# Expert-phase tensor queue: the waits ahead of the QKV matmuls on PSUM bank 1 are reworked

A Trainium2 kernel in raw Bass, reviewed for correctness before it was run.

## The reference

~~~python
import numpy as np
import jax
import jax.numpy as jnp
def _softmax(x, axis=-1):
    return jax.nn.softmax(x, axis=axis)
def _gelu(x):
    return jax.nn.gelu(x, approximate=True)
def _silu(x):
    return jax.nn.silu(x)
def _sigmoid(x):
    return jax.nn.sigmoid(x)
def _layernorm(x, axis=-1, eps=1e-05):
    m = jnp.mean(x, axis=axis, keepdims=True)
    v = jnp.var(x, axis=axis, keepdims=True)
    return (x - m) / jnp.sqrt(v + eps)
def _scatter_add(tgt, idx, src, axis=0):
    return tgt.at[idx].add(src)
def _segment_sum(src, seg, n):
    return jax.ops.segment_sum(src, seg, n)
kernel_name = 'mk_prb_d1_jaxref_r4_11a083'
def setup_inputs(seed: int=0):
    np.random.seed(seed)
    _w = jnp.asarray
    def _L0_attn_setup():
        import jax, jax.numpy as jnp
        import numpy as np
        import math
        D = 256
        CHUNK = 64
        B = 4
        S = 1024
        def _layernorm(x, g, b, eps=1e-05):
            mu = jnp.mean(x, axis=-1, keepdims=True)
            var = jnp.mean((x - mu) ** 2, axis=-1, keepdims=True)
            return (x - mu) * jax.lax.rsqrt(var + eps) * g + b
        key = jax.random.key(seed)
        ks = jax.random.split(key, 8)
        lin = lambda k: jax.random.normal(k, (D, D), jnp.float32) * 0.02
        return {'x': jax.random.normal(ks[0], (B, S, D), jnp.float32), 'Wk': lin(ks[1]), 'bk': jnp.zeros((D,), jnp.float32), 'Wv': lin(ks[2]), 'bv': jnp.zeros((D,), jnp.float32), 'Wq': lin(ks[3]), 'bq': jnp.zeros((D,), jnp.float32), 'Wkp': lin(ks[4]), 'bkp': jnp.zeros((D,), jnp.float32), 'Wqp': lin(ks[5]), 'bqp': jnp.zeros((D,), jnp.float32), 'phase_scale': jnp.ones((D,), jnp.float32) * math.pi, 'ln_g': jnp.ones((D,), jnp.float32), 'ln_b': jnp.zeros((D,), jnp.float32), 'Wo': lin(ks[6]), 'bo': jnp.zeros((D,), jnp.float32)}
    _L0_attn_in = _L0_attn_setup()
    def _L0_ffn_setup():
        import math
        import jax, jax.numpy as jnp
        import numpy as np
        E = 8
        H = 256
        HP = 128
        SPARSITY = 8
        N_ROTATE = 64
        ROPE_BASE = 10000.0
        def _rope(x, pos):
            half = N_ROTATE // 2
            inv_freq = 1.0 / ROPE_BASE ** (jnp.arange(half, dtype=jnp.float32) * 2.0 / N_ROTATE)
            ang = pos.astype(jnp.float32)[..., None] * inv_freq
            sin, cos = (jnp.sin(ang), jnp.cos(ang))
            x1, x2 = (x[..., :half], x[..., half:])
            return jnp.concatenate([x1 * cos - x2 * sin, x2 * cos + x1 * sin], axis=-1)
        key = jax.random.key(seed)
        k1, k2, k3, k4 = jax.random.split(key, 4)
        B, T = (4, 2048)
        X = jax.random.normal(k1, (B, T, H), dtype=jnp.float32)
        Wr = jax.random.uniform(k2, (E, H), minval=-1 / math.sqrt(H), maxval=1 / math.sqrt(H), dtype=jnp.float32)
        bq = 1 / math.sqrt(3 * HP)
        Wqkv = jax.random.uniform(k3, (E, H, 3 * HP), minval=-bq, maxval=bq, dtype=jnp.float32)
        bo = 1 / math.sqrt(H * E)
        Wo = jax.random.uniform(k4, (E, HP, H), minval=-bo, maxval=bo, dtype=jnp.float32)
        return {'X': X, 'Wr': Wr, 'Wqkv': Wqkv, 'Wo': Wo}
    _L0_ffn_in = _L0_ffn_setup()
    _d = {'L0_attn_x': _L0_attn_in['x'], 'L0_attn_Wk': _L0_attn_in['Wk'], 'L0_attn_bk': _L0_attn_in['bk'], 'L0_attn_Wv': _L0_attn_in['Wv'], 'L0_attn_bv': _L0_attn_in['bv'], 'L0_attn_Wq': _L0_attn_in['Wq'], 'L0_attn_bq': _L0_attn_in['bq'], 'L0_attn_Wkp': _L0_attn_in['Wkp'], 'L0_attn_bkp': _L0_attn_in['bkp'], 'L0_attn_Wqp': _L0_attn_in['Wqp'], 'L0_attn_bqp': _L0_attn_in['bqp'], 'L0_attn_phase_scale': _L0_attn_in['phase_scale'], 'L0_attn_ln_g': _L0_attn_in['ln_g'], 'L0_attn_ln_b': _L0_attn_in['ln_b'], 'L0_attn_Wo': _L0_attn_in['Wo'], 'L0_attn_bo': _L0_attn_in['bo'], 'L0_ffn_Wr': _L0_ffn_in['Wr'], 'L0_ffn_Wqkv': _L0_ffn_in['Wqkv'], 'L0_ffn_Wo': _L0_ffn_in['Wo']}
    _x0 = _d['L0_attn_x']
    _d['L0_attn_x'] = jax.random.normal(jax.random.fold_in(jax.random.key(seed), 1), (16, 1024, 256), dtype=_x0.dtype)
    del _x0
    return _d
def reference(L0_attn_x, L0_attn_Wk, L0_attn_bk, L0_attn_Wv, L0_attn_bv, L0_attn_Wq, L0_attn_bq, L0_attn_Wkp, L0_attn_bkp, L0_attn_Wqp, L0_attn_bqp, L0_attn_phase_scale, L0_attn_ln_g, L0_attn_ln_b, L0_attn_Wo, L0_attn_bo, L0_ffn_Wr, L0_ffn_Wqkv, L0_ffn_Wo):
    def _L0_attn_ref(x, Wk, bk, Wv, bv, Wq, bq, Wkp, bkp, Wqp, bqp, phase_scale, ln_g, ln_b, Wo, bo):
        import jax, jax.numpy as jnp
        import numpy as np
        import math
        D = 256
        CHUNK = 64
        B = 4
        S = 1024
        def _layernorm(x, g, b, eps=1e-05):
            mu = jnp.mean(x, axis=-1, keepdims=True)
            var = jnp.mean((x - mu) ** 2, axis=-1, keepdims=True)
            return (x - mu) * jax.lax.rsqrt(var + eps) * g + b
        batch, seq_len, dim = x.shape
        key = jnp.einsum('bsd,ed->bse', x, Wk) + bk
        value = jnp.einsum('bsd,ed->bse', x, Wv) + bv
        query = jnp.einsum('bsd,ed->bse', x, Wq) + bq
        key_phase = jnp.tanh(jnp.einsum('bsd,ed->bse', key, Wkp) + bkp) * phase_scale
        query_phase = jnp.tanh(jnp.einsum('bsd,ed->bse', query, Wqp) + bqp) * phase_scale
        bound_real = value * jnp.cos(key_phase)
        bound_imag = value * jnp.sin(key_phase)
        pad_len = -seq_len % CHUNK
        if pad_len > 0:
            pad = ((0, 0), (0, pad_len), (0, 0))
            bound_real = jnp.pad(bound_real, pad)
            bound_imag = jnp.pad(bound_imag, pad)
            query_phase = jnp.pad(query_phase, pad)
        padded_len = seq_len + pad_len
        nc = padded_len // CHUNK
        br = bound_real.reshape(batch, nc, CHUNK, dim)
        bi = bound_imag.reshape(batch, nc, CHUNK, dim)
        qp = query_phase.reshape(batch, nc, CHUNK, dim)
        mem_real = jnp.cumsum(br, axis=2)
        mem_imag = jnp.cumsum(bi, axis=2)
        retrieved = mem_real * jnp.cos(qp) + mem_imag * jnp.sin(qp)
        retrieved = retrieved.reshape(batch, padded_len, dim)[:, :seq_len]
        retrieved = retrieved / math.sqrt(dim)
        out = jnp.einsum('bsd,ed->bse', _layernorm(retrieved, ln_g, ln_b), Wo) + bo
        return x + out
    def _L0_ffn_ref(X, Wr, Wqkv, Wo):
        import math
        import jax, jax.numpy as jnp
        import numpy as np
        E = 8
        H = 256
        HP = 128
        SPARSITY = 8
        N_ROTATE = 64
        ROPE_BASE = 10000.0
        def _rope(x, pos):
            half = N_ROTATE // 2
            inv_freq = 1.0 / ROPE_BASE ** (jnp.arange(half, dtype=jnp.float32) * 2.0 / N_ROTATE)
            ang = pos.astype(jnp.float32)[..., None] * inv_freq
            sin, cos = (jnp.sin(ang), jnp.cos(ang))
            x1, x2 = (x[..., :half], x[..., half:])
            return jnp.concatenate([x1 * cos - x2 * sin, x2 * cos + x1 * sin], axis=-1)
        B, T, _ = X.shape
        k = min(max(T // SPARSITY, 2), T)
        logits = jax.nn.sigmoid(jnp.einsum('bth,eh->bte', X, Wr))
        topk_vals, topk_I = jax.lax.top_k(logits.transpose(0, 2, 1), k)
        idx_flat = topk_I.reshape(B, E * k)
        Xg = jnp.take_along_axis(X, idx_flat[:, :, None], axis=1).reshape(B, E, k, H)
        QKV = jnp.einsum('beki,eij->bekj', Xg, Wqkv)
        Q, K, V = jnp.split(QKV, 3, axis=-1)
        Q = jnp.concatenate([_rope(Q[..., :N_ROTATE], topk_I), Q[..., N_ROTATE:]], axis=-1)
        K = jnp.concatenate([_rope(K[..., :N_ROTATE], topk_I), K[..., N_ROTATE:]], axis=-1)
        M = topk_I[..., :, None] >= topk_I[..., None, :]
        scores = jnp.einsum('bekd,bemd->bekm', Q, K) / math.sqrt(HP)
        scores = jnp.where(M, scores, -jnp.inf)
        A = jax.nn.softmax(scores, axis=-1)
        AV = jnp.einsum('bekm,bemd->bekd', A, V)
        AV = AV * topk_vals[..., None]
        Xpre = jnp.einsum('bekj,eji->beki', AV, Wo)
        out = jnp.zeros((B, T, H), dtype=X.dtype)
        out = out.at[jnp.arange(B)[:, None], idx_flat].add(Xpre.reshape(B, E * k, H))
        return out
    x = L0_attn_x
    xn = _layernorm(x, axis=-1)
    x = x + _L0_attn_ref(xn, L0_attn_Wk, L0_attn_bk, L0_attn_Wv, L0_attn_bv, L0_attn_Wq, L0_attn_bq, L0_attn_Wkp, L0_attn_bkp, L0_attn_Wqp, L0_attn_bqp, L0_attn_phase_scale, L0_attn_ln_g, L0_attn_ln_b, L0_attn_Wo, L0_attn_bo) + _L0_ffn_ref(xn, L0_ffn_Wr, L0_ffn_Wqkv, L0_ffn_Wo)
    return x
_drawn_inputs = setup_inputs
def setup_inputs(seed=0):
    import zlib
    import numpy as np
    out = dict(_drawn_inputs(seed))
    spreads = {'L0_attn_bk': (0.0, 0.8),
     'L0_attn_bv': (0.0, 0.1),
     'L0_attn_bq': (0.0, 0.8),
     'L0_attn_bkp': (0.0, 0.293),
     'L0_attn_bqp': (0.0, 0.1),
     'L0_attn_phase_scale': (3.1415927410125732, 0.6),
     'L0_attn_ln_g': (1.0, 0.6),
     'L0_attn_ln_b': (0.0, 0.483),
     'L0_attn_bo': (0.0, 0.372)}
    factors = {'L0_ffn_Wr': 8.0, 'L0_ffn_Wqkv': 8.0, 'L0_ffn_Wo': 8.0, 'L0_attn_Wk': 3.387}
    for name, (base, spread) in spreads.items():
        noise = np.random.default_rng([zlib.crc32(name.encode()), seed]).standard_normal(out[name].shape)
        drawn = base * np.exp(spread * noise) if base else spread * noise
        out[name] = jnp.asarray(drawn.astype(out[name].dtype))
    for name, factor in factors.items():
        out[name] = (out[name] * factor).astype(out[name].dtype)
    return out
~~~

## The kernel before

This version failed with a data race:

~~~text
PsumBankConflict: PSUM bank conflict (core 0): Activation READ(bank1) and the earlier PE WRITE(bank1) both use PSUM bank 1, partitions 0-31, and nothing orders them: the earlier instruction is PE instruction #2107 and engine Activation is only synchronized with PE instructions through #2099. Two engines may not access one 2048-byte PSUM bank within the same 32-partition quadrant at the same time, reads included and whether or not their bytes overlap (here partitions 0-127 on PE and 0-127 on Activation): the bank is one single-ported RAM per partition and the hardware does not arbitrate. On trn2 the NEFF runs to completion and NRT reports TRAINIUM_NC_ERROR_TYPE_PSUM_COLLISION (NRT_EXEC_COMPLETED_WITH_ERR, code 1004), a colliding read can return corrupted data and a colliding Activation or DVE write is mostly dropped; measured for every pairing of a PE write, an Activation read or write and a DVE read or write in one block, clean across quadrants and across banks. Order the two with a semaphore wait, or put them on different banks. (neuron-cc's scheduler fences such pairs, in a pass concourse does not run; Tile serializes the accesses to each PSUM bank.)
Prior Instruction I-1580 :  PE Matmult out=[dt.float32@bank1_set:[[512, 128], [1, 386]]] in=[dt.float32r@xn_split_set+772:[[4096, 128], [1, 386]], dt.float32r@w_split_set+640:[[3072, 128], [1, 128]]] start_tensor_calc=False stop_tensor_calc=True tile_size=(128, 128) tile_position=(0, 0)  update:S[qkv_mm]++1
[cut]
~~~

Parts that the change does not touch are left out, as marked.

~~~python
from contextlib import ExitStack
import numpy as np
import concourse.bass as bass
import concourse.mybir as mybir
F32 = mybir.dt.float32
F32R = mybir.dt.float32r
BF16 = mybir.dt.bfloat16
I32 = mybir.dt.int32
I16 = mybir.dt.int16
U32 = mybir.dt.uint32
ALU = mybir.AluOpType
ACT = mybir.ActivationFunctionType
AX = mybir.AxisListType
P = 128
NB, SEQ, D = 16, 1024, 256
NTOK = NB * SEQ
CH = 64
FC = D // P
HALF = 512
TPH = HALF // P
TPB = SEQ // P
UNITS = NB * (SEQ // HALF) * FC
PAIRS = UNITS - 4
HALVES = UNITS // 2
E, HP, ROT = 8, 128, 64
RH = ROT // 2
K = SEQ // 8
GROW = D + 3 * RH
QW = 3 * HP + 2
EPS = 1e-5
TWO_PI = float(2 * np.pi)
ROUND = float(1.5 * 2 ** 23)
MASKED = -1e30
SCALE = float(HP) ** -0.5
EXPERT_UNITS = NB * E
def build(nc, x, Wk, bk, Wv, bv, Wq, bq, Wkp, bkp, Wqp, bqp, phase_scale, ln_g, ln_b, Wo, bo, Wr, Wqkv, Wfo,
          rope, out):
    with ExitStack() as ctx:
        def sb(name, shape, dt=F32):
            return ctx.enter_context(nc.sbuf_tensor(name, shape, dt))
        def sem(name):
            return ctx.enter_context(nc.semaphore(name))
        xn_rows = nc.dram_tensor("xn_rows", [NTOK, GROW], F32, kind="Internal").ap()
        logit_rows = nc.dram_tensor("logit_rows", [2, NB, E, SEQ], F32, kind="Internal").ap()
# ... lines 45 to 108 left out
        picked = sb("picked", [P, K])
        row_base = sb("row_base", [P, EXPERT_UNITS], I32)
        row_ids = sb("row_ids", [P, EXPERT_UNITS], I32)
        w_fo = x_sb[:, 0].rearrange("p t d -> p (t d)").rearrange("p (e d) -> p e d", e=E)
        trig_flat = trig[:, :, :, :, :].rearrange("p s c n t -> p (s c n t)")
# ... lines 114 to 133 left out
        ps = [ctx.enter_context(nc.psum_tensor(f"bank{i}", [P, 512], F32)) for i in range(8)]
# ... lines 135 to 152 left out
            "k_mm", "q_mm", "v_mm", "tanh_done", "whole_done", "frac_done", "abs_done", "trig_done", "bound_done",
            "memory_done", "turned_done", "retr_done", "square_done", "proj_mm", "proj_done", "msq_done",
            "var_done", "var2e_done", "rstd2_done", "final_done", "base1_done", "base_done")]
        lg_in, exp_done, gate_step, top_step, ids_mm, ids_done, row_base_set, wr_col_done = [sem(n) for n in (
            "lg_in", "exp_done", "gate_step", "top_step", "ids_mm", "ids_done", "row_base_set",
            "wr_col_done")]
        gathered = [sem(f"gathered{i}") for i in range(8)]
        scattered = [sem(f"scattered{i}") for i in range(4)]
        (ids_in_set, ids_out_set, xg_mm, xg_hi_done, xg_lo_done, wx_hi_done, wx_lo_done, qkv_mm, turn_done, rope_done, qkv_done,
         gate_done, qkt_mm, qkt_done, score_mm, max_done, prob_done, probt_mm, probt_done, av_mm,
         av_done, xp_mm, denom_done, scale_done, xp_done) = [sem(n) for n in (
            "ids_in_set", "ids_out_set", "xg_mm", "xg_hi_done", "xg_lo_done", "wx_hi_done", "wx_lo_done", "qkv_mm", "turn_done", "rope_done",
            "qkv_done", "gate_done", "qkt_mm", "qkt_done", "score_mm", "max_done", "prob_done",
            "probt_mm", "probt_done", "av_mm", "av_done", "xp_mm", "denom_done", "scale_done", "xp_done")]
        block = ctx.enter_context(nc.Block())
        def wait(eng, s, count):
            if not isinstance(count, int) or count > 0:
                eng.wait_ge(s, count)
        def settle(eng, passed):
            eng.sem_inc(passed, 1)
        def run_steps(eng, step, begin=-4):
            for s in range(begin, 8):
                step(s // 8, s % 8, s)
            with eng.Fori(1, UNITS // 8 - 1) as k:
                for m in range(8):
                    step(k, m, None)
            for s in range(UNITS - 8, UNITS + 7):
                step(s // 8, s % 8, s)
        def has(s, lo, hi):
            return s is None or lo <= s < hi
        def run_expert_steps(eng, step):
            for i in range(-5, 8):
                step(i // 8, i % 8, i)
            with eng.Fori(1, EXPERT_UNITS // 8 - 2) as k:
                for m in range(8):
                    step(k, m, None)
            for i in range(EXPERT_UNITS - 16, EXPERT_UNITS + 3):
                step(i // 8, i % 8, i)
        x_tiles = x.rearrange("b (t p) d -> b p t d", p=P)
        out_tiles = out.rearrange("b (t p) d -> b p t d", p=P)
        out_rows = out.rearrange("b t d -> (b t) d")
        xn_tiles = xn_rows.rearrange("(b t p) d -> b p t d", b=NB, p=P)
        @block.sync
        def _(sp):
            def load_x(b, slot, i):
                sp.dma_start(x_sb[:, slot, 2 * i:2 * i + 2], x_tiles[b][:, 2 * i:2 * i + 2]
                             ).then_inc(x_in[slot][i], 16)
            for n, w in enumerate((Wk, Wq, Wkp, Wqp, Wv, Wo)):
                sp.dma_start(w_nat[:, n], w.rearrange("(a p) d -> p a d", p=P)).then_inc(w_in, 16)
            for n, v in enumerate((bk, bq, bkp, bqp, bv, phase_scale, ln_g, ln_b)):
                sp.dma_start(vec_rows[2 * n:2 * n + 2, :], v.rearrange("(a p) -> a p", p=P)).then_inc(vec_in, 16)
            sp.dma_start(bo_row[:, :], bo.rearrange("(a n) -> a n", a=1)).then_inc(bo_in, 16)
            sp.dma_start(wr_nat[:, :], Wr).then_inc(wr_in, 16)
            for i in range(TPB // 2):
                load_x(0, 0, i)
            for slot in range(2):
                sp.dma_start(xn_sb[:, slot, :, D:GROW], rope.rearrange("(t p) d -> p t d", p=P)
                             ).then_inc(rope_in, 16)
            for i in range(TPB // 2):
                load_x(1, 1, i)
            def step(k, m, s):
                b = 2 * k + m // 4
                slot = (m // 4) % 2
                if s == UNITS:
                    for half in range(2):
                        sp.wait_ge(lg_out[half], 32 * NB)
                    sp.wait_ge(trig_done, 2 * UNITS)
                    for part, place in enumerate((lg, gate)):
                        sp.dma_start(place, logit_rows[part].rearrange("b e t -> (b e) t")).then_inc(lg_in, 16)
                if m % 4 == 1 and has(s, 0, UNITS):
                    sp.wait_ge(xn_done, 8 * b + 8)
                    if s is not None and s < 4:
                        sp.wait_ge(rope_in, 32)
                    sp.dma_start(xn_tiles[b], xn_sb[:, slot]).then_inc(xn_out[slot], 16)
                if m % 2 == 1 and has(s, 1, UNITS):
                    half = m // 2 % 2
                    sp.wait_ge(lg_copied, 4 * k + m // 2 + 1)
                    for part in range(2):
                        sp.dma_start(logit_rows[part, b][:, half * HALF:(half + 1) * HALF],
                                     lg_sb[part * E:(part + 1) * E, half, :]).then_inc(lg_out[half], 16)
                if has(s, 2, UNITS - 6):
                    xb = 2 * k + (m - 2) // 4
                    sp.wait_ge(base1_done, 8 * k + m - 1)
                    load_x(xb + 2, ((m - 2) // 4) % 2, (m - 2) % 4)
                if m % 2 == 0 and has(s, 8, UNITS + 7):
                    h_b, j = 2 * k + (m - 8) // 4, ((m - 8) // 2) % 2
                    sp.wait_ge(final_done, 4 * (4 * k + (m - 8) // 2) + 4)
                    sp.dma_start(out_tiles[h_b][:, TPH * j:TPH * j + TPH, :],
                                 base_sb[:, ((m - 8) // 4) % 2, TPH * j:TPH * j + TPH, :]).then_inc(out_out[j], 16)
            run_steps(sp, step)
            sp.wait_ge(base_done, UNITS)
            sp.dma_start(w_fo, Wfo.rearrange("e j d -> j e d")).then_inc(wfo_in, 16)
            for j in range(2):
                sp.wait_ge(xn_out[j], 16 * NB // 2)
            for e in range(E):
                sp.dma_start(w_qkv[:, e, :, 0:3 * HP], Wqkv[e].rearrange("(h p) j -> p h j", p=P)
                             ).then_inc(ffn_in, 16)
            for j in range(2):
                sp.wait_ge(out_out[j], 16 * NB)
        @block.tensor
        def _(pe):
            pe.wait_ge(pool_set, 4)
            pe.wait_ge(w_in, 16 * 6)
            for n in range(4):
                for a in range(2):
                    for c in range(2):
                        mm = pe.transpose(ps[n][:, c * D + a * P:c * D + (a + 1) * P],
                                          w_nat[:, 2 + n, a, c * P:(c + 1) * P], ident[:, :])
                mm.then_inc(wt_mm, 1)
            pe.wait_ge(vec_in, 16 * 8)
            pe.transpose(ps[4][:, 0:16], vec_rows[:, :], ident[0:16, 0:16]).then_inc(vec_mm, 1)
            pe.wait_ge(wr_in, 16)
            for c in range(2):
                mm = pe.transpose(ps[5][:, c * E:(c + 1) * E], wr_nat[:, c * P:(c + 1) * P], ident[0:E, 0:E])
            mm.then_inc(vec_mm, 1)
            pe.wait_ge(wt_done, 4)
            pe.wait_ge(vec_done, 2)
            for n in range(2):
                for c in range(2):
                    for a in range(2):
                        mm = pe.matmul(ps[n][:, c * D:(c + 1) * D], w_nat[:, n, a, c * P:(c + 1) * P],
                                       w_tr[:, n, a, :], start=(a == 0), stop=(a == 1))
                mm.then_inc(fold_mm, 1)
            for n in range(2):
                for c in range(2):
                    for a in range(2):
                        mm = pe.matmul(ps[2][:, 2 * n + c:2 * n + c + 1], w_tr[:, n, a, c * P:(c + 1) * P],
                                       vec[:, n, a:a + 1], start=(a == 0), stop=(a == 1))
            mm.then_inc(fold_mm, 1)
            pe.wait_ge(dve_set, 6)
            for c in range(2):
                mm = pe.matmul(ps[3][:, 0:D], mean_w[:, :], wo_g[:, c, :], start=(c == 0), stop=(c == 1))
            mm.then_inc(fold_mm, 1)
            pe.wait_ge(bo_in, 16)
            for c in range(2):
                pe.matmul(ps[6][:, 0:D], lnb_cols[:, c, :], w_tr[:, 3, c, :], start=(c == 0), stop=False)
            pe.matmul(ps[6][:, 0:D], ones[0:1, :], bo_row[:, :], start=False, stop=True).then_inc(fold_mm, 1)
            pe.wait_ge(fold_done, 3)
            pe.wait_ge(split_done, 6)
            K_BANK, Q_BANK, TP_BANK, LG_BANK = ps[0], ps[1], ps[4], ps[5]
            def step(k, m, s):
                u = 8 * k + m
                b = 2 * k + m // 4
                j, f = (m // 2) % 2, m % 2
                slot = (m // 4) % 2
                if has(s, 0, UNITS):
                    wait(pe, lo_done, u - m % 2 + 2)
                    for n, bank, ready in ((0, K_BANK, k_mm), (1, Q_BANK, q_mm), (2, ps[2 + m % 2], v_mm)):
                        if n < 2:
                            wait(pe, tanh_done, 2 * u - 1 + n)
                        else:
                            wait(pe, bound_done, u - 1)
                        for g, (wp, part) in enumerate(((0, xn_lo), (1, xn_hi), (0, xn_hi))):
                            for c in range(2):
                                mm = pe.matmul(bank[:, :], w_split[:, n, c, wp, f * P:(f + 1) * P],
                                               part[:, j, c, :], start=(g + c == 0), stop=(g + c == 3))
                        mm.then_inc(ready, 1)
                    if m % 2 == 0:
                        wait(pe, lg_copied, 4 * k + m // 2)
                    for c in range(2):
                        mm = pe.matmul(LG_BANK[0:2 * E, :], wr_split[:, c, :, :].rearrange("p h e -> p (h e)"),
                                       (xn_lo, xn_hi)[m % 2][:, j, c, :], start=(m % 2 + c == 0),
                                       stop=(m % 2 + c == 2))
                    if m % 2 == 1:
                        mm.then_inc(lg_mm, 1)
                if has(s, -3, PAIRS + 1):
                    q, mq = u - 1, (m - 1) % 8
                    wait(pe, xn_done, 2 * q + 10)
                    wait(pe, hi_done, q + 4)
                    for t in range(2):
                        for c in range(2):
                            mm = pe.transpose(TP_BANK[:, c * D + t * P:c * D + (t + 1) * P],
                                              xn_sb[:, (mq // 4 + 1) % 2, 2 * (mq % 4) + t, c * P:(c + 1) * P],
                                              ident[:, :])
                    mm.then_inc(tp_mm, 1)
                first = m % 2 == 0
                if has(s, 4, UNITS + 4):
                    h, mh = 4 * k + (m - (4 if first else 5)) // 2, ((m - (4 if first else 5)) // 2) % 2
                    wait(pe, square_done, 2 * h + 2)
                    for t in range(0, 2) if first else range(2, 4):
                        bank = ps[6 + t % 2]
                        wait(pe, proj_done, 4 * h + t - 1)
                        for c in range(2):
                            pe.matmul(bank[:, 0:D + 1], retr[:, mh, c, t * P:(t + 1) * P], wo_c[:, c, :],
                                      start=(c == 0), stop=(c == 1))
                        for c in range(2):
                            mm = pe.matmul(bank[:, D + 1:D + 2], retr_sq[:, mh, c, t * P:(t + 1) * P],
                                           ones[:, 0:1], start=(c == 0), stop=(c == 1))
                        mm.then_inc(proj_mm, 1)
            run_steps(pe, step)
            pe.wait_ge(top_step, 64)
            pe.wait_ge(proj_done, 4 * HALVES)
            pe.transpose(ps[0][:, 0:P], picked[:, :], ident[:, :]).then_inc(ids_mm, 1)
            pe.wait_ge(ids_done, 1)
            pe.wait_ge(wfo_in, 16)
            def expert_step(k, m, i):
                n = 8 * k + m
                if has(i, 0, EXPERT_UNITS):
                    if m == 0:
                        wait(pe, wx_lo_done, k + 2 if i is None else min(k + 2, 2 * E))
                    wait(pe, xg_lo_done, n + 1)
                    row = k // 2 % 2 * 2
                    for g, (xpart, wp) in enumerate(((1, 0), (0, 1), (0, 0))):
                        for c in range(2):
                            mm = pe.matmul(ps[1][:, 0:QW], xg_split[:, m % 2, xpart, c * P:(c + 1) * P],
                                           w_cur[:, row + c, wp, :], start=(g + c == 0), stop=(g + c == 3))
                    mm.then_inc(qkv_mm, 1)
                if has(i, 1, EXPERT_UNITS + 1):
                    wait(pe, rope_done, n)
                    for t in range(2):
                        mm = pe.transpose(ps[2][:, t * K:(t + 1) * K], qkv[:, (m - 1) % 4, t * HP:(t + 1) * HP],
                                          ident[:, :])
                    mm.then_inc(qkt_mm, 1)
                if has(i, 2, EXPERT_UNITS + 2):
                    wait(pe, prob_done, n - 1)
                    pe.transpose(ps[4][:, 0:K], probs[:, m % 2, :], ident[:, :]).then_inc(probt_mm, 1)
                if has(i, 3, EXPERT_UNITS + 3):
                    wait(pe, av_done, n - 2)
                    if i is not None and i > EXPERT_UNITS:
                        wait(pe, xp_done, n - 4)
                    pe.matmul(ps[6 + (m - 3) % 2][:, 0:D], av_t[:, (m - 3) % 2, :],
                              w_fo[:, (k + (m - 3) // 8) // 2, :], start=True, stop=True).then_inc(xp_mm, 1)
                if has(i, -2, EXPERT_UNITS - 2):
                    g = (m + 2) % 8
                    wait(pe, xg_lo_done, n + 2)
                    pe.wait_ge(gathered[g], 16 * (k + (m + 2) // 8) + 16)
                    for c in range(2):
                        mm = pe.transpose(ps[0][:, c * P:(c + 1) * P], xg[:, g, c * P:(c + 1) * P], ident[:, :])
                    mm.then_inc(xg_mm, 1)
                if has(i, 1, EXPERT_UNITS + 1):
                    u = (m - 1) % 2
                    wait(pe, qkt_done, n)
                    pe.matmul(ps[3][:, 0:K], qk_t[:, u, 0, :], qk_t[:, u, 1, :], start=True, stop=False)
                    pe.matmul(ps[3][:, 0:K], ident_bf[:, :], causal[:, :], start=False, stop=True
                              ).then_inc(score_mm, 1)
                if has(i, 2, EXPERT_UNITS + 2):
                    wait(pe, probt_done, n - 1)
                    pe.matmul(ps[5][:, 0:K], qkv[:, (m - 2) % 4, 2 * HP:3 * HP], probs_t[:, m % 2, :],
                              start=True, stop=True).then_inc(av_mm, 1)
            run_expert_steps(pe, expert_step)
        @block.scalar
        def _(act):
            nc.scalar.preload_act_table_set("silu_and_others")
            for n in range(4):
                act.wait_ge(wt_mm, n + 1)
                nc.scalar.activation(w_tr[:, n], ps[n][:, :].rearrange("p (c d) -> p c d", c=2), ACT.Copy
                                     ).then_inc(wt_done, 1)
            act.wait_ge(vec_mm, 1)
            nc.scalar.activation(vec[:, :, :], ps[4][:, 0:16].rearrange("p (n a) -> p n a", a=2), ACT.Copy
                                 ).then_inc(vec_done, 1)
            act.wait_ge(vec_mm, 2)
            nc.scalar.activation(wr_t[:, :, :], ps[5][:, 0:2 * E].rearrange("p (c e) -> p c e", c=2), ACT.Copy
                                 ).then_inc(vec_done, 1)
            for n in range(2):
                act.wait_ge(fold_mm, n + 1)
                nc.scalar.activation(w_split[:, n, :, 0, :], ps[n][:, :].rearrange("p (c d) -> p c d", c=2),
                                     ACT.Copy).then_inc(w_hi_done, 1)
            def step(k, m, s):
                u = 8 * k + m
                b = 2 * k + m // 4
                f, slot = m % 2, (m // 4) % 2
                q, mq = u - 1, (m - 1) % 8
                if s == UNITS + 2:
                    nc.scalar.preload_act_table_set("exp_and_others")
                    act.wait_ge(gate_step, 1)
                    nc.scalar.activation(gate, lg, ACT.Exp, scale=-1.0).then_inc(exp_done, 1)
                if has(s, -3, PAIRS + 1):
                    qslot = (mq // 4 + 1) % 2
                    if mq % 4 == 0:
                        wait(act, xn_out[qslot], 16 * (k + ((m - 1) // 4 + 1) // 2))
                    wait(act, base1_done, u - 4)
                    wait(act, shift_done, q + 5)
                    for t in range(2):
                        nc.scalar.activation(xn_sb[:, qslot, 2 * (mq % 4) + t, 0:D],
                                             x_sb[:, qslot, 2 * (mq % 4) + t, :], ACT.Identity,
                                             bias=shift[:, mq % 2, t:t + 1], scale=rstd[:, mq % 2, t:t + 1]
                                             ).then_inc(xn_done, 1)
                if has(s, 0, UNITS):
                    wait(act, frac_done, u - 1)
                    for n, (bank, ready) in enumerate(((ps[0], k_mm), (ps[1], q_mm))):
                        act.wait_ge(ready, u + 1)
                        nc.scalar.activation(tanhs[:, m % 2, n, :], bank[:, :], ACT.Tanh,
                                             bias=kq_bias[:, n, f:f + 1]).then_inc(tanh_done, 1)
                if has(s, 1, UNITS + 1):
                    p = (m - 1) % 2
                    wait(act, frac_done, u)
                    wait(act, turned_done, u - 2)
                    nc.scalar.activation(frac_abs[:, p], frac[:, p], ACT.Abs).then_inc(abs_done, 1)
                    nc.scalar.activation(trig[:, p, 1], frac[:, p], ACT.Sin, scale=TWO_PI).then_inc(trig_done, 1)
                    wait(act, abs_done, u)
                    nc.scalar.activation(trig[:, p, 0], frac_abs[:, p], ACT.Sin, scale=-TWO_PI,
                                         bias=halfpi[:, 0:1]).then_inc(trig_done, 1)
                if has(s, 2, UNITS + 2):
                    wait(act, retr_done, u - 1)
                    wait(act, proj_mm, 4 * (4 * k + (m - 2) // 2) - 4)
                    r = ((m - 2) // 2) % 2
                    nc.scalar.activation(retr_sq[:, r, f, :], retr[:, r, f, :], ACT.Square
                                         ).then_inc(square_done, 1)
                first = m % 2 == 0
                if has(s, 4, UNITS + 4):
                    h, mh = 4 * k + (m - (4 if first else 5)) // 2, ((m - (4 if first else 5)) // 2) % 2
                    wait(act, final_done, 4 * h - (6 if first else 4))
                    for t in range(0, 2) if first else range(2, 4):
                        wait(act, proj_mm, 4 * h + t + 1)
                        nc.scalar.activation(proj[:, mh, t, :], ps[6 + t % 2][:, 0:D + 2], ACT.Copy
                                             ).then_inc(proj_done, 1)
                if m % 2 == 1 and has(s, 1, UNITS):
                    wait(act, lg_mm, 4 * k + m // 2 + 1)
                    wait(act, lg_out[m // 2 % 2], 32 * b)
                    nc.scalar.activation(lg_sb[:, m // 2 % 2, :], ps[5][0:2 * E, :], ACT.Copy
                                         ).then_inc(lg_copied, 1)
                if has(s, -3, PAIRS + 1):
                    wait(act, tp_mm, q + 5)
                    wait(act, lo_done, q + 3)
                    both = ps[4][:, :].rearrange("p (c d) -> p c d", c=2)
                    nc.scalar.activation(xn_stage[:, mq % 2], both, ACT.Copy).then_inc(stage_done, 1)
                    nc.scalar.activation(xn_hi[:, mq // 2 % 2, :, mq % 2 * D:(mq % 2 + 1) * D], both, ACT.Copy
                                         ).then_inc(hi_done, 1)
            run_steps(act, step)
            def expert_step(k, m, i):
                n = 8 * k + m
                if has(i, 0, EXPERT_UNITS):
                    wait(act, qkv_mm, n + 1)
                    nc.scalar.activation(qkv[:, m % 4, :], ps[1][:, 0:QW], ACT.Copy).then_inc(qkv_done, 1)
                if has(i, 2, EXPERT_UNITS + 2):
                    wait(act, probt_mm, n - 1)
                    nc.scalar.activation(probs_t[:, m % 2, :], ps[4][:, 0:K], ACT.Copy).then_inc(probt_done, 1)
                if has(i, -2, EXPERT_UNITS - 2):
                    wait(act, xg_mm, n + 3)
                    nc.scalar.activation(xg_split[:, m % 2, 0, :], ps[0][:, 0:D], ACT.Copy).then_inc(xg_hi_done, 1)
                if has(i, 1, EXPERT_UNITS + 1):
                    mp = (m - 1) % 4
                    wait(act, max_done, n)
                    nc.scalar.activation(probs[:, mp % 2, :], ps[3][:, 0:K], ACT.Exp, scale=SCALE,
                                         bias=neg_max[:, mp % 2:mp % 2 + 1], accum_out=row_sum[:, mp:mp + 1]
                                         ).then_inc(prob_done, 1)
                    wait(act, qkv_done, n)
                    nc.scalar.activation(gate_e[:, mp:mp + 1], qkv[:, mp, 3 * HP:3 * HP + 1], ACT.Exp, scale=-1.0
                                         ).then_inc(gate_done, 1)
                if has(i, 2, EXPERT_UNITS + 2):
                    wait(act, av_mm, n - 1)
                    nc.scalar.activation(av_t[:, m % 2, :], ps[5][:, 0:K], ACT.Copy).then_inc(av_done, 1)
                if m == 1 and has(i, 0, EXPERT_UNITS - 16):
                    split_hi(k + 2)
            def split_hi(r):
                nc.scalar.activation(w_cur[:, r % 4, 0, :], w_rows[:, r, :], ACT.Copy
                                     ).then_inc(wx_hi_done, 1)
            act.wait_ge(ffn_in, 16 * E)
            act.wait_ge(wr_col_done, 2)
            act.wait_ge(v_mm, UNITS)
            act.wait_ge(lg_mm, 2 * NB)
            split_hi(0)
            split_hi(1)
            act.wait_ge(ids_done, 1)
            run_expert_steps(act, expert_step)
        @block.vector
        def _(dve):
            nc.vector.memset(ones[:, :], 1.0).then_inc(dve_set, 1)
            nc.vector.memset(mean_w[:, :], 1.0 / D).then_inc(dve_set, 1)
            nc.vector.memset(halfpi[:, :], float(np.pi / 2))
            nc.vector.memset(power[:, :], -0.5)
            nc.vector.memset(restart[:, :], 1.0).then_inc(bn_done, 1)
            nc.vector.memset(wo_c[:, :, D:D + 1], 1.0)
            dve.wait_ge(bn_done, 1)
            nc.vector.memset(restart[:, :].rearrange("p (n c) -> p n c", c=CH)[:, :, 0:1], 0.0
                             ).then_inc(bn_done, 1)
            BN0 = 2
            def step(k, m, s):
                u = 8 * k + m
                f = m % 2
                has_pair, has_unit, had_unit = has(s, -4, PAIRS), has(s, 0, UNITS), has(s, 1, UNITS + 1)
                has_stats = m % 2 == 0 and has(s, 6, UNITS + 5)
                first = m % 2 == 1
                has_final = has(s, 7, UNITS + 7)
                slot = (m // 4 + 1) % 2
                p = (m - 1) % 2
                if s == UNITS + 2:
                    dve.wait_ge(lg_in, 32)
                    nc.vector.tensor_tensor(lg, lg, gate, ALU.add).then_inc(gate_step, 1)
                if s == UNITS + 3:
                    dve.wait_ge(base_done, UNITS)
                    dve.wait_ge(exp_done, 1)
                    nc.vector.tensor_scalar(gate, gate, 1.0, None, ALU.add).then_inc(gate_step, 1)
                    dve.wait_ge(gate_step, 2)
                    nc.vector.reciprocal(gate2, gate).then_inc(gate_step, 1)
                both = tanhs[:, m % 2].rearrange("p n t -> p (n t)")
                def final(t):
                    mf = m - (7 if first else 8)
                    mh = (mf // 2) % 2
                    row = base_sb[:, (mf // 4) % 2, TPH * mh + t, :]
                    nc.vector.scalar_tensor_tensor(out=row, in0=proj[:, mh, t, 0:D],
                                                   scalar=rstd2[:, mh, t:t + 1], in1=row,
                                                   op0=ALU.mult, op1=ALU.add).then_inc(final_done, 1)
                if has_pair:
                    wait(dve, x_in[slot][m % 4], 16 * (k + (m // 4 + 1) // 2) + 16)
                    for t in range(2):
                        nc.vector.bn_stats(bn[:, m % 2, t, :], x_sb[:, slot, 2 * (m % 4) + t, :]).then_inc(bn_done, 1)
                if has_unit:
                    if s == 1:
                        wait(dve, frac_done, 1)
                    wait(dve, tanh_done, 2 * u + 2)
# ... lines 554 to 684 left out
            def expert_step(k, m, i):
                n = 8 * k + m
                if has(i, 1, EXPERT_UNITS + 1):
                    wait(dve, qkt_mm, n)
                    nc.vector.tensor_copy(qk_t[:, (m - 1) % 2], ps[2][:, 0:2 * K].rearrange("p (t k) -> p t k", t=2)
                                          ).then_inc(qkt_done, 1)
                if has(i, 0, EXPERT_UNITS):
                    heads = qkv[:, m % 4, 0:2 * HP]
                    rotated = heads.rearrange("p (t h r) -> p t h r", t=2, r=RH)[:, :, 0:2, :]
                    row = xg[:, m, :]
                    cos = row[:, D:D + RH].unsqueeze(1).unsqueeze(1).to_broadcast([P, 2, 2, RH])
                    wait(dve, qkv_done, n + 1)
                    nc.vector.tensor_tensor(turn_a[:, m % 2], rotated, cos, ALU.mult).then_inc(turn_done, 1)
                    for h in range(2):
# ... lines 699 to 702 left out
                    nc.vector.tensor_tensor(
                        heads.rearrange("p (t j) -> p t j", t=2)[:, :, 0:ROT], turn_a[:, m % 2].rearrange("p t h r -> p t (h r)"),
                        turn_b[:, m % 2].rearrange("p t h r -> p t (h r)"), ALU.add).then_inc(rope_done, 1)
                if has(i, 1, EXPERT_UNITS + 1):
                    u = (m - 1) % 2
                    wait(dve, score_mm, n)
                    nc.vector.tensor_scalar(scratch_s[:, :], ps[3][:, 0:K], -SCALE, None, ALU.mult, ALU.min,
                                            accum_out=neg_max[:, u:u + 1]).then_inc(max_done, 1)
                has_out = has(i, 3, EXPERT_UNITS + 3)
                if has_out:
                    u = (m - 3) % 4
                    wait(dve, gate_done, n - 2)
                    nc.vector.scalar_tensor_tensor(out=denom[:, :], in0=gate_e[:, u:u + 1], scalar=1.0,
                                                   in1=row_sum[:, u:u + 1], op0=ALU.add, op1=ALU.mult
                                                   ).then_inc(denom_done, 1)
                if has(i, -2, EXPERT_UNITS - 2):
                    wait(dve, xg_hi_done, n + 3)
                    here = xg_split[:, m % 2]
                    nc.vector.tensor_tensor(here[:, 1, :], ps[0][:, 0:D], here[:, 0, :].bitcast(F32), ALU.subtract
                                            ).then_inc(xg_lo_done, 1)
                if m == 3 and has(i, 0, EXPERT_UNITS - 16):
                    split_lo(k + 2)
                if has_out:
# ... lines 726 to 734 left out
        def _(pool):
# ... lines 736 to 799 left out
            def expert_step(k, m, i):
                n = 8 * k + m
                if has(i, -5, EXPERT_UNITS - 5):
                    g = (m + 5) % 8
                    if m % 4 == 0 or i == -5:
                        count = 4 - m % 4 if i is None else min(4 - m % 4, EXPERT_UNITS - 5 - i)
                        wait(pool, xg_mm, n + 1)
                        nc.gpsimd.tensor_copy(ids_in[:, m:m + count], row_ids[:, bass.ds(n + 5, count)]
# ... lines 808 to 814 left out
                    ).then_inc(gathered[g], 16)
                if has(i, 3, EXPERT_UNITS + 3):
                    g = (m - 3) % 4
                    ks = 2 * k + (m - 3) // 4
                    wait(pool, scattered[g], 16 * ks)
                    if m % 4 == 0 or i == 3:
                        count = 4 - m % 4 if i is None else min(4 - m % 4, EXPERT_UNITS + 3 - i)
                        nc.gpsimd.tensor_copy(ids_out[:, m:m + count], row_ids[:, bass.ds(n - 3, count)]
                                              ).then_inc(ids_out_set, 1)
# ... lines 824 to 831 left out
            for g in range(4):
                pool.wait_ge(scattered[g], 16 * EXPERT_UNITS // 4)
def rope_rows():
    inv_freq = (1.0 / np.float32(10000.0) ** (np.arange(RH, dtype=np.float32) * np.float32(2.0) / np.float32(ROT))
# ... lines 836 to 839 left out
_INS = ["L0_attn_x", "L0_attn_Wk", "L0_attn_bk", "L0_attn_Wv", "L0_attn_bv", "L0_attn_Wq", "L0_attn_bq",
        "L0_attn_Wkp", "L0_attn_bkp", "L0_attn_Wqp", "L0_attn_bqp", "L0_attn_phase_scale", "L0_attn_ln_g",
        "L0_attn_ln_b", "L0_attn_Wo", "L0_attn_bo", "L0_ffn_Wr", "L0_ffn_Wqkv", "L0_ffn_Wo"]
def kernel(**inputs):
# ... lines 844 to 847 left out
    for name in _INS:
        a = np.ascontiguousarray(inputs[name])
        arrays[f"in_{name}"] = a
        args.append(nc.dram_tensor(f"in_{name}", a.shape, mybir.dt.from_np(a.dtype), kind="ExternalInput").ap())
    arrays["rope_rows"] = rope_rows()
    args.append(nc.dram_tensor("rope_rows", [SEQ, 3 * RH], F32, kind="ExternalInput").ap())
    args.append(nc.dram_tensor("out_x", [NB, SEQ, D], F32, kind="ExternalOutput").ap())
# ... lines 855 to 858 left out
~~~

## The change

The QKV matmuls of every expert unit share one PSUM bank, so the tensor engine now waits until the scalar engine has copied out the previous unit before it overwrites that bank. The former wait for the split activations is dropped wherever the transposes of the preceding step have already waited for the same count. It is kept for the last unit, whose preceding step has no such transposes. This restores the ordering on bank 1 without adding a wait to the steady-state loop.

~~~diff
--- before.py
+++ after.py
@@ -349,9 +349,11 @@
                 n = 8 * k + m
                 if has(i, 0, EXPERT_UNITS):
                     if m == 0:
                         wait(pe, wx_lo_done, k + 2 if i is None else min(k + 2, 2 * E))
-                    wait(pe, xg_lo_done, n + 1)
+                    wait(pe, qkv_done, n)
+                    if i == EXPERT_UNITS - 1:
+                        wait(pe, xg_lo_done, n + 1)
                     row = k // 2 % 2 * 2
                     for g, (xpart, wp) in enumerate(((1, 0), (0, 1), (0, 0))):
                         for c in range(2):
                             mm = pe.matmul(ps[1][:, 0:QW], xg_split[:, m % 2, xpart, c * P:(c + 1) * P],
~~~

## The check

The check is the build for the chip, then a run in the instruction-level simulator with its race detector on. The run must end, and the outputs must be finite and agree with the reference within bounds. The ways it can end:

A. it passes
B. a data race: two accesses to the same memory (SBUF, PSUM or DRAM) that nothing orders, a PSUM bank conflict among them
C. a semaphore race: a wait that different increments can meet, or an increment or clear that is not ordered with a wait and can change what the wait sees
D. deadlock or hang: instructions wait on each other for ever, whether the build finds the cycle, the simulator stops, or the run times out
E. NaN or inf turns up in an output or on the way
F. wrong values: finite, but they differ from the reference by more than the check allows
G. a read of memory that was never written or still holds another tile's data, or an access out of bounds
H. the build refuses the kernel: no space, an operand or instruction that the hardware rules do not allow, or a check of the builder such as low-precision accumulation
I. the chip stops the program with an error

## The review, before the run

Step i below means n = 8k + m. PE, ACT and DVE each run steps -5 to 130.

**Bank 1, the reported conflict.** PE writes `ps[1]` in step i, and ACT copies it to `qkv[:, m % 4, :]` after `wait(act, qkv_mm, n + 1)`. The copy increments `qkv_done` once per unit. The new `wait(pe, qkv_done, n)` means units 0 to i-1 have been copied out, which is exactly the previous reader. At i=0 the count is 0 and the wait is skipped. Phase 1's last reader of this bank, the tanh, lies behind `pe.wait_ge(proj_done, 4 * HALVES)`. The Trainium skill's PSUM page requires order per bank and quadrant, and this gives it.

**The removed wait.** PE reads `xg_split[:, m % 2]` for unit i and needs `xg_lo_done >= i+1`. The transposes of step i-1 execute `wait(pe, xg_lo_done, n + 2)`, which is (i-1)+2 = i+1 on the same queue. That branch runs for steps -2 to 125, so it covers units 0 to 126. Unit 127 has the explicit `if i == EXPERT_UNITS - 1`. This step falls in the static tail (112 to 130), so `i` is an integer there. The seams at steps 7/8 and 111/112 also hold. The high half is covered because DVE waits for `xg_hi_done` before it makes the low half.

**Reuse of `xg_split`.** ACT overwrites slot i%2 for unit i+2 only after `wait(act, xg_mm, n + 3)`. PE signals that after step i's QKV matmuls.

**Deadlock.** PE step i needs ACT's first operation of step i-1, which needs PE's first group of step i-1 and the whole of ACT step i-2. That ACT step needs at most `av_mm` i-3, `xg_mm` i+1 and `max_done` i-2, all produced by PE or DVE steps no later than i-2. At i=127 the wait needs 128 low halves, and DVE makes 128 in steps -2 to 125. No cycle found.

**Other banks in the expert phase.**
- `ps[0]`: `xg_lo_done, n + 2` covers both ACT's and DVE's reads of the previous unit.
- `ps[2]`: step i-1 already waited for `qkt_done` i-1.
- `ps[3]`: `wait(pe, prob_done, n - 1)` precedes the score matmul. ACT's exp itself follows DVE's read through `max_done`.
- `ps[4]`: step i-1 waited for `probt_done` i-2.
- `ps[5]`: `wait(pe, av_done, n - 2)` stands ahead of the AV matmul.
- `ps[6]`/`ps[7]`: the previous reader is DVE's output work for unit i-5 in DVE step i-2. `rope_done` >= i comes from DVE step i-1, so it covers that read through i=128. Steps 129 and 130 use `wait(pe, xp_done, n - 4)`.

**SBUF rings.** `qkv` has four slots. Its last PE reader of unit i-4 is the AV matmul of step i-2, before the QKV group that ACT waits for. `probs`, `probs_t`, `av_t`, `qk_t` and `neg_max` have two slots each, and each rewrite waits for a later PE signal than the last read. `w_cur` has four rows. Row k+2 is rewritten at m=1 (high half, ACT) and m=3 (low half, DVE), after PE has left the expert that used row k-2, and `wx_lo_done, k + 2` is capped at 16.

**Semaphores and numerics.** `qkv_done` has one producer, in order, and a maximum of 128. Operands, dtypes and accumulation flags are unchanged, so the arithmetic is the same.

**Least trust.** The earlier run stopped at unit 1's bank-1 write, so it gives little evidence about the later steady state. The Pool gathers into `xg` need unit i-3's rope to be finished. `wait(pool, xg_mm, n + 1)` at every fourth step does not give that for all four slots, so a wait among the omitted lines must. Omitted lines also hold DVE's output scaling and the buffer aliases. The edit weakens none of these orderings.

Chances: A 74%, B 12%, C 2%, D 3%, E 1%, F 5%, G 1%, H 1%, I 1%.
Forecast: A

## The result

The version passed the check.

## Why

**Bank 1, the reported conflict.** PE writes `ps[1][:, 0:QW]` in step n, and ACT copies it out into `qkv[:, m % 4, :]`. In the version before, PE's only wait there, apart from `wx_lo_done` at m == 0, was `wait(pe, xg_lo_done, n + 1)`. The low half of unit n needs ACT's high half of unit n. ACT makes that in step n-2, after the bank-1 copy of unit n-2. So the old wait proved copies up to unit n-2, while the bank's last reader is the copy of unit n-1. It was one step short.

The tool message agrees. Operand `w_split_set+640` is slot 1, part 0, second column half (512 + 128), if `xg_split` is laid out as it is indexed. So the unit is odd. Between the last QKV matmul of unit 0 and that of unit 1, PE issues two transposes and six matmuls, which is eight. With waits left uncounted, 2107 - 8 = 2099, the last PE instruction that ACT was synchronized with. That fits ACT's copy of unit 0 against PE's write for unit 1.

**The new wait.** `wait(pe, qkv_done, n)` is met when the copies of units 0 to n-1 have finished, because each copy increments `qkv_done` once and no other printed line increments it. This names the bank's last reader. At n=0 the count is 0 and the wait is skipped; `pe.wait_ge(proj_done, 4 * HALVES)` has closed phase 1.

**The dropped wait.** Unit n's split still needs `xg_lo_done` at n+1. The transpose branch of step n-1 waits `wait(pe, xg_lo_done, n + 2)`, which is n+1 for that step. It runs in steps -2 to 125, so it covers units 0 to 126. Unit 127 has `if i == EXPERT_UNITS - 1:`, and step 127 lies in the unrolled tail (112 to 130), where `i` is an integer.

**No cycle.** PE's step n needs an ACT copy from step n-1, and that copy needs only `qkv_mm` at n plus earlier ACT work. In the expert steps, that work waits on PE and DVE products of step n-2 or before.

**Slips that would break it (not run).** With `qkv_done, n - 1`, the wait would prove no more than the old one did, and the conflict would return. With `n + 1`, take the code order first. In PE step n the wait stands before the matmul that raises `qkv_mm` to n+1. In ACT step n the copy that raises `qkv_done` to n+1 stands behind `wait(act, qkv_mm, n + 1)`. PE would then wait for ACT and ACT for PE, already at unit 0.

**What is not settled.** Two things changed together and no run separates them. The guard for unit 127 may not be needed. PE's step 126 waits `wait(pe, qkt_done, n)`, and DVE's copy for that count follows the low half of unit 127 in DVE's queue. Whether that alone would satisfy the detector is not run. The Pool gathers and DVE's output scaling lie partly in omitted lines. For them the pass is the evidence, not the reading.

## On a chip

The Trainium skill's PSUM page says that the chip does not arbitrate bank collisions and reports them with status 1004; the pass and the code show the reported pair ordered by a completion increment on ACT's copy, which does not depend on timing. Left open are, among other things, speed and the accuracy of the chip's own Exp, Tanh and Sin tables, for which the skill's ScalarE page gives error budgets. No chip run is shown.

## The review in hindsight

The forecast was right. The step that decided it was reading `wait(pe, qkv_done, n)` as a count: units 0 to i-1 copied out, "which is exactly the previous reader". The second was the shift of one step in `wait(pe, xg_lo_done, n + 2)`, followed to its last trip and to unit 127.

Two gaps are real. The review never worked out why the old wait fell short, although ACT's step order shows that it proved copies only to unit n-2. That count would have shown the size of the repair. It also stated that the earlier run "stopped at unit 1's bank-1 write" without counting. The operand offset and the eight instructions between #2099 and #2107 do support the unit, though the message names ACT's read as the later access of the pair.

It accepted the guard for unit 127 as the cover without noting that `qkt_done` in step 126 may already give the order. That does not affect the outcome. The 12% on a data race rested mostly on omitted lines, which was reasonable.

## What to carry to other kernels

When a PSUM bank is written by one engine and copied out by another, count which unit's copy the writer's wait really proves. A wait on a different semaphore may imply the copy, but one step too early, as it did here. When a wait is dropped because an earlier one on the same queue covers it, find the trips in which that earlier branch does not run, and check the first and last units separately.
